# A change to a kernel

A Trainium2 kernel in raw Bass. Each change is traced through the code before it is run; then its result is given, and at the end why.

## The inputs

The reference program's inputs, by name, type and shape:

~~~text
L0_attn_x: float32 [32, 256, 128]
L0_attn_W_in: float32 [128, 256]
L0_attn_b_in: float32 [256]
L0_attn_basis_real: float32 [256, 8]
L0_attn_basis_imag: float32 [256, 8]
L0_attn_ln_w: float32 [16]
L0_attn_ln_b: float32 [16]
L0_attn_theta: float32 [8]
L0_attn_omega: float32 [8]
L0_attn_sigma: float32 [8]
L0_attn_W_sp: float32 [8, 256]
L0_attn_b_sp: float32 [256]
L0_attn_W_g: float32 [256, 256]
L0_attn_b_g: float32 [256]
L0_attn_W_out: float32 [256, 128]
L0_attn_b_out: float32 [128]
L0_attn_norm_w: float32 [128]
L0_attn_norm_b: float32 [128]
L0_ffn_Wq: float32 [128, 128]
L0_ffn_Wk: float32 [128, 128]
L0_ffn_Wv: float32 [128, 128]
L0_ffn_Wo: float32 [128, 128]
L0_ffn_g1: float32 [128]
L0_ffn_b1: float32 [128]
L0_ffn_g2: float32 [128]
L0_ffn_b2: float32 [128]
L0_ffn_Wg: float32 [128, 8]
L0_ffn_W1: float32 [8, 128, 64]
L0_ffn_W2: float32 [8, 64, 128]
~~~

## The kernel

This version passes the check below. Parts that the changes do not touch are left out, as marked.

~~~python
from contextlib import ExitStack
import concourse.bass as bass
from concourse import mybir
F32 = mybir.dt.float32
BF16 = mybir.dt.bfloat16
U32 = mybir.dt.uint32
ALU = mybir.AluOpType
ACT = mybir.ActivationFunctionType
AX_X = mybir.AxisListType.X
EPS = 1e-5
P = 128
HEADS = 16
GROUP = 4
GROUPS = HEADS // GROUP
ORDER = [8 * u + 2 * j + o for u in range(HEADS // 8) for o in range(2) for j in range(GROUP)]
SPAN = 16
TERMS = ((0, 0), (0, 1), (1, 0), (0, 2), (2, 0), (1, 1))
PART_ROW = 32
SHIFT_ROW = PART_ROW + 8 * len(TERMS)
STACK_ROWS = SHIFT_ROW + 2
UNROLL = 4
WEIGH_AT = (7, 10, 12)
P_RING = 8
GATE_COLS = 96
class Batch:
    def __init__(self, turn, offset):
        self.turn, self.offset = turn, offset
    def ago(self, n):
        return Batch(self.turn, self.offset - n)
    def past(self, n):
        return self.turn is not None or self.offset >= n
    def turnof(self, n):
        return self.offset % n
    def index(self):
        return self.offset if self.turn is None else self.turn * UNROLL + self.offset
class Count:
    def __init__(self, sem, per, every=1):
        self.sem, self.per, self.every = sem, per, every
    def at(self, b, n=None):
        value = self.per * (b.offset // self.every) + (self.per if n is None else n)
        assert value > 0
        if b.turn is None:
            return value
        return b.turn * (self.per * (UNROLL // self.every)) + value
def build(nc, x, W_in, b_in, W_sp_bias, W_g, b_g, W_out, b_out, norm_w, norm_b,
          Wq, Wk, Wv, Wo, g1, b1, g2, b2, Wgate, W1, W2, out):
    B, T, D = x.shape
    TT = T // P
    DIN = W_in.shape[1]
    FB = DIN // P
    DK = D // HEADS
    E, _, EH = W1.shape
    HB = E * EH // P
    EPB = P // EH
    N = T
    assert D == P and TT == 2 and DIN == 2 * P and DK == 8 and EPB == 2 and E == 8
    SCALE = float(DK) ** -0.5
    with ExitStack() as ctx:
        def sb(name, shape, dt=F32):
            return ctx.enter_context(nc.sbuf_tensor(name, shape, dt))
        def bank(name):
            return ctx.enter_context(nc.psum_tensor(name, [P, 512], F32))
        def sem(name):
            return ctx.enter_context(nc.semaphore(name))
        def count(name, per, every=1):
            if every == 1:
                return Count(sem(name), per)
            return [Count(sem(f"{name}{k}"), per, every) for k in range(every)]
# ... lines 69 to 71 left out
        w_in = sb("w_in", [P, DIN])
        w_inT = sb("w_inT", [P, FB, P])
        w_g = sb("w_g", [P, FB, DIN])
        b_in_c = sb("b_in_c", [P, FB])
        b_g_c = sb("b_g_c", [P, FB])
        b_sp_c = sb("b_sp_c", [P, FB])
# ... lines 78 to 110 left out
        L = sb("L", [P, 2, TT, D])
        Lb = sb("Lb", [P, TT, D])
        xb = sb("xb", [P, 2, TT, D])
        LT = sb("LT", [P, N])
        th = sb("th", [P, FB, N])
        sg = sb("sg", [P, FB, N])
# ... lines 117 to 138 left out
        k_stack = [sb(f"k_stack{k}", [STACK_ROWS, HEADS, N], BF16) for k in range(4)]
# ... lines 140 to 167 left out
        mix_wide = sb("mix_wide", [P, HB, N])
        hid = sb("hid", [P, 2, HB, N])
        hidw = sb("hidw", [P, HB, N])
        ob = sb("ob", [P, TT, D])
        mix_dram = nc.dram_tensor("mix_dram", [E, N], F32, kind="Internal").ap()
        bank_s = [bank(f"bank_s{k}") for k in range(2)]
        bank_m = [bank(f"bank_m{k}") for k in range(2)]
        bank_o = bank("bank_o")
        bank_a = bank("bank_a")
        bank_c = bank("bank_c")
        bank_d = bank("bank_d")
        carrier = sem("carrier")
        s_load_mix = sem("s_load_mix")
        s_load = sem("s_load")
        s_const = sem("s_const")
        s_zero = sem("s_zero")
        s_set = sem("s_set")
        s_copied = sem("s_copied")
        s_fold_v = sem("s_fold_v")
        s_fold_p = sem("s_fold_p")
        x_in = count("x_in", 16, 2)
        st1 = count("st1", TT)
        mv1_ok = count("mv1_ok", TT)
        ve1_ok = count("ve1_ok", 1)
        rstd1_ok = count("rstd1_ok", 1)
        L_ok = count("L_ok", TT)
        Lb_ok = count("Lb_ok", 1)
        xb_ok = count("xb_ok", 1)
        LT_up = count("LT_up", 1)
        LT_ok = count("LT_ok", 1)
        z_up = count("z_up", 1)
        th_ok = count("th_ok", FB)
        sg_ok = count("sg_ok", 1)
        gT_ok = count("gT_ok", FB)
        o_up = count("o_up", 1)
        r_ok = count("r_ok", 1)
        st2 = count("st2", TT)
        mv2_ok = count("mv2_ok", TT)
        ve2_ok = count("ve2_ok", 1)
        rstd2_ok = count("rstd2_ok", 1)
        a_ok = count("a_ok", TT)
        x1_ok = count("x1_ok", 2)
        st3 = count("st3", TT)
        mv3_ok = count("mv3_ok", TT)
        ve3_ok = count("ve3_ok", 2)
# ... lines 213 to 226 left out
        low_ok = count("low_ok", 1)
        stacked = count("stacked", 16 * 2 * len(TERMS), 2)
        m_up = count("m_up", HEADS)
        m_ok = count("m_ok", HEADS)
# ... lines 231 to 276 left out
        TURNS = (B - 4 - LOOP0) // UNROLL
        AFTER = LOOP0 + UNROLL * TURNS
        LAST = B + 3
        def slots(eng, slot):
            def batches(s, turn=None):
                def at(ahead):
                    b = s + ahead
                    return Batch(turn, b) if turn is not None or 0 <= b < B else None
                return at
            for s in range(FIRST, LOOP0):
                slot(batches(s))
            with eng.Fori(0, TURNS) as turn:
                for u in range(UNROLL):
                    slot(batches(LOOP0 + u, turn))
            for s in range(AFTER, LAST):
                slot(batches(s))
        def carry(eng, b):
            if b.turn is not None:
                eng.sem_inc(carrier, 1)
        def v_places(k):
            two = v_one[:, k, :, :, :].rearrange("p t h c -> p (t h c)").rearrange("p (u q c) -> p u q c", q=4, c=SPAN)
            return two[:, :, 0:4:3, :]
        block = ctx.enter_context(nc.Block())
        @block.sync
        def _(eng):
            def row(v):
                return v.rearrange("(o n) -> o n", o=1).broadcast_to([P, v.shape[0]])
            def cols(v):
                return v.rearrange("(c p) -> p c", p=P)
            def slot(at):
# ... lines 307 to 355 left out
            def store(b):
                eng.wait_ge(ob_ok.sem, ob_ok.at(b))
                carry(eng, b)
                eng.dma_start(out[b.index(), :, :].rearrange("(t p) d -> p t d", p=P), ob[:, :, :])\
                   .then_inc(o_out.sem, 16)
            def load_x(b):
                k = b.turnof(2)
                if b.past(2):
                    eng.wait_ge(xb_ok.sem, xb_ok.at(b.ago(2)))
                    carry(eng, b)
                    eng.wait_ge(L_ok.sem, L_ok.at(b.ago(2)))
                    carry(eng, b)
                eng.dma_start(xin[:, k, :, :], x[b.index(), :, :].rearrange("(t p) d -> p t d", p=P))\
                   .then_inc(x_in[k].sem, 16)
            def stack_up(b, part):
                for t, pair in enumerate(TERMS):
                    for which, stack in enumerate((q_stack[b.turnof(4)], k_stack[b.turnof(4)])):
                        if pair[which] == part:
                            row = PART_ROW + DK * t
                            eng.dma_start(stack[row:row + DK, :, :], parts[:, part, which, :])\
                               .then_inc(stacked[b.turnof(2)].sem, 16)
            def shift(b, half):
                k4, k2 = b.turnof(4), b.turnof(2)
                eng.wait_ge(mlo_ok.sem, mlo_ok.at(b, half + 1))
                carry(eng, b)
                eng.wait_ge(mhi_ok.sem, mhi_ok.at(b, half + 1))
                carry(eng, b)
                if b.past(4):
                    eng.wait_ge(s_up.sem, s_up.at(b.ago(4)))
                    carry(eng, b)
                hs = slice(half * (HEADS // 2), (half + 1) * (HEADS // 2))
                eng.dma_start(q_stack[k4][SHIFT_ROW:SHIFT_ROW + 1, hs, :], max_hi[:, half, :])\
                   .then_inc(shift_in[half][k2].sem, 16)
                eng.dma_start(q_stack[k4][SHIFT_ROW + 1:SHIFT_ROW + 2, hs, :], max_lo[:, half, :])\
                   .then_inc(shift_in[half][k2].sem, 16)
            mix_loads = [
                (w_in[:, :], W_in), (w_g[:, :, :], W_g.rearrange("(j p) n -> p j n", p=P)),
                (b_in_c[:, :], cols(b_in)), (b_g_c[:, :], cols(b_g)), (b_sp_c[:, :], cols(W_sp_bias)),
                (w_out[:, :, :], W_out.rearrange("(j p) n -> p j n", p=P)),
                (b_out_r[:, :], row(b_out)), (norm_w_r[:, :], row(norm_w)), (norm_b_r[:, :], row(norm_b)),
            ]
            loads = [
                (w_qkv[:, 0, :], Wq), (w_qkv[:, 1, :], Wk), (w_qkv[:, 2, :], Wv), (w_o[:, :], Wo),
                (g1_c[:, :], cols(g1)), (b1_c[:, :], cols(b1)), (g2_c[:, :], cols(g2)), (b2_c[:, :], cols(b2)),
                (w_gate[:, :], Wgate), (w_1[:, :, :], W1.rearrange("e d h -> d e h")),
                (w_2[:, :, :], W2.rearrange("(j o) h d -> (o h) j d", o=EPB)),
            ]
            assert (len(mix_loads), len(loads)) == (MIX_LOADS, LOADS)
            load_x(Batch(None, 0))
            for to, of in mix_loads:
                eng.dma_start(to, of, allow_slow_non_contiguous=True).then_inc(s_load_mix, 16)
            for to, of in loads:
                eng.dma_start(to, of, allow_slow_non_contiguous=True).then_inc(s_load, 16)
            eng.wait_ge(s_set, 2)
            copies = 0
            for stack in k_stack + q_stack[1:]:
                eng.dma_start(stack[0:PART_ROW, :, :], q_stack[0][0:PART_ROW, :, :]).then_inc(s_copied, 16)
                copies += 1
            for stack in k_stack[1:]:
                eng.dma_start(stack[SHIFT_ROW:STACK_ROWS, :, :], k_stack[0][SHIFT_ROW:STACK_ROWS, :, :])\
                   .then_inc(s_copied, 16)
                copies += 1
# ... lines 418 to 421 left out
        def _(eng):
# ... lines 423 to 428 left out
            eng.iota(iota_e[:, :], pattern=[[1, E]], base=0, channel_multiplier=0,
                     allow_small_or_imprecise_dtypes=True).then_inc(s_const, 1)
            eng.wait_ge(s_const, 4)
            eng.memset(v_one[:, :, :, :, :], 0.0).then_inc(s_zero, 1)
# ... lines 433 to 436 left out
            assert SET_POOL == 6
            eng.wait_ge(s_load_mix, 16 * MIX_LOADS)
            def wide(v):
                return v[:, :].rearrange("p (o d) -> p o d", o=1).broadcast_to([P, TT, D])
            def slot(at):
                b = at(3)
                if b:
# ... lines 444 to 451 left out
                    for t in range(TT):
                        eng.tensor_scalar(a[:, t, :], r[:, b.turnof(2), t, :], mv2[:, t, 0:1], rstd2[:, t:t + 1],
                                          ALU.subtract, ALU.mult).then_inc(a_ok.sem, 1)
                b = at(4)
                if b:
# ... lines 457 to 477 left out
                if b:
                    k = b.turnof(2)
                    eng.wait_ge(a_ok.sem, a_ok.at(b))
                    if b.past(1):
                        eng.wait_ge(x1_ok.sem, x1_ok.at(b.ago(1)))
                    eng.tensor_tensor(aw[:, :, :], a[:, :, :], wide(norm_w_r), ALU.mult).then_inc(x1_ok.sem, 1)
                    eng.wait_ge(x1_ok.sem, x1_ok.at(b, 1))
                    eng.wait_ge(xb_ok.sem, xb_ok.at(b))
                    if b.past(2):
                        eng.wait_ge(kept.sem, kept.at(b.ago(2)))
                        eng.wait_ge(L3_ok.sem, L3_ok.at(b.ago(2)))
                        eng.wait_ge(n3_ok.sem, n3_ok.at(b.ago(2)))
                    eng.tensor_tensor(x1[:, k, :, :], aw[:, :, :], xb[:, k, :, :], ALU.add)\
                       .then_inc(x1_ok.sem, 1)
                b = at(4)
                if b:
                    k = b.turnof(2)
                    eng.wait_ge(L_ok.sem, L_ok.at(b))
                    if b.past(1):
                        eng.wait_ge(r_ok.sem, r_ok.at(b.ago(1)))
                    eng.tensor_tensor(Lb[:, :, :], L[:, k, :, :], wide(b_out_r), ALU.add)\
                       .then_inc(Lb_ok.sem, 1)
                b = at(2)
                if b:
                    eng.wait_ge(mid_ok.sem, mid_ok.at(b))
                    if b.past(1):
                        eng.wait_ge(stacked[b.ago(1).turnof(2)].sem, stacked[b.ago(1).turnof(2)].at(b.ago(1)))
                    eng.tensor_tensor(parts[:, 2, :, :], rest[:, :, :], parts[:, 1, :, :], ALU.subtract)\
                       .then_inc(low_ok.sem, 1)
                b = at(4)
                if b:
                    eng.wait_ge(th_ok.sem, th_ok.at(b))
                    if b.past(1):
                        eng.wait_ge(gT_ok.sem, gT_ok.at(b.ago(1)))
                    carry(eng, b)
                    eng.tensor_scalar(sg[:, :, :], th[:, :, :], 0.5, 0.5, ALU.mult, ALU.add)\
                       .then_inc(sg_ok.sem, 1)
                b = at(3)
                if b:
                    k = b.turnof(2)
                    eng.wait_ge(ve3_ok.sem, ve3_ok.at(b))
                    if b.past(2):
                        eng.wait_ge(n3_ok.sem, n3_ok.at(b.ago(2)))
                        eng.wait_ge(L3_ok.sem, L3_ok.at(b.ago(2)))
                    eng.tensor_tensor(rstd3[:, k, :, :].rearrange("p k t -> p (k t)"),
                                      ve3[:, :, :].rearrange("p k t -> p (k t)"), minus_half[:, 0:2 * TT],
                                      ALU.pow).then_inc(rstd3_ok.sem, 1)
                b = at(-3)
                if b:
# ... lines 527 to 530 left out
                    for t in range(TT):
                        ts = slice(t * P, (t + 1) * P)
                        eng.tensor_tensor(hidw[:, :, ts], hid[:, b.turnof(2), :, ts], mix_wide[:, :, ts], ALU.mult)\
                           .then_inc(hw_ok.sem, 1)
                b = at(2)
                if b:
                    k, k4 = b.turnof(2), b.turnof(4)
                    eng.wait_ge(rstd3_ok.sem, rstd3_ok.at(b))
                    if b.past(1):
                        eng.wait_ge(L3c_ok.sem, L3c_ok.at(b.ago(1)))
                    carry(eng, b)
                    for t in range(TT):
                        eng.tensor_scalar(L3[:, t, :], x1[:, k, t, :], mv3[:, k, t, 0:1],
                                          rstd3[:, k, 0, t:t + 1], ALU.subtract, ALU.mult).then_inc(L3_ok.sem, 1)
                    if b.turn is None and b.offset == 0:
                        eng.wait_ge(s_fold_v, FOLD_V)
                    eng.wait_ge(L3_ok.sem, L3_ok.at(b))
                    if b.past(4):
                        eng.wait_ge(x2_ok.sem, x2_ok.at(b.ago(4)))
                    eng.tensor_tensor(L3c[:, k4, :, :], L3[:, :, :], wide(c_row), ALU.add).then_inc(L3c_ok.sem, 1)
                b = at(-1)
                if b:
# ... lines 553 to 561 left out
                    eng.tensor_tensor(x12[:, k4, :, :], x1_kept[:, k4, :, :], x2[:, b.turnof(2), :, :],
                                      ALU.add).then_inc(x12_ok.sem, 1)
            slots(eng, slot)
        @block.scalar
        def _(eng):
            def slot(at):
                for h in range(HEADS):
# ... lines 569 to 600 left out
                    if b and h == 6:
                        eng.wait_ge(z_up.sem, z_up.at(b))
                        if b.past(1):
                            eng.wait_ge(sg_ok.sem, sg_ok.at(b.ago(1)))
                        if b.turn is None and b.offset == 0:
                            eng.wait_ge(s_fold_v, FOLD_MIX)
                        for f in range(FB):
                            eng.activation(th[:, f, :], bank_a[:, f * N:(f + 1) * N], ACT.Tanh,
                                           bias=b_z_half[:, f:f + 1], scale=0.5).then_inc(th_ok.sem, 1)
                    b = at(-2)
                    if b and h == 13:
                        eng.wait_ge(mwT_up.sem, mwT_up.at(b))
                        if b.past(1):
                            eng.wait_ge(mw_out.sem, mw_out.at(b.ago(1)))
                        eng.activation(mix_wT[:, :], bank_d[0:E * TT, 0:P], ACT.Copy).then_inc(mwT_ok.sem, 1)
                    b = at(3)
                    if b and h == 12:
# ... lines 618 to 622 left out
                    if b and h == 14:
                        eng.wait_ge(qk_up.sem, qk_up.at(b))
                        if b.turn is None and b.offset == 0:
                            eng.wait_ge(s_fold_v, FOLD_V)
                        if b.past(1):
                            eng.wait_ge(rest_ok.sem, rest_ok.at(b.ago(1)))
# ... lines 629 to 633 left out
                    if b and h == 1:
                        eng.wait_ge(n4T_up.sem, n4T_up.at(b))
                        if b.past(2):
                            eng.wait_ge(h_up.sem, h_up.at(b.ago(2)))
                        eng.activation(n4T[:, b.turnof(2), :], bank_d[:, 0:N], ACT.Copy).then_inc(n4T_ok.sem, 1)
                    if b and h in (5, 7):
                        j0 = h - 5
# ... lines 641 to 675 left out
            def max_high(b, half):
                eng.wait_ge(mT_up.sem, mT_up.at(b, half + 1))
                if b.past(1):
                    eng.wait_ge(shift_in[half][b.turnof(2) ^ 1].sem, shift_in[half][b.turnof(2) ^ 1].at(b.ago(1)))
                eng.activation(max_hi[:, half, :], bank_c[0:HEADS // 2 * TT, 0:P], ACT.Copy).then_inc(mhi_ok.sem, 1)
            def turn_copy(b, u):
                eng.wait_ge(pv_up.sem, pv_up.at(b, 2 * u + 2))
                if b.past(1):
                    eng.wait_ge(tok_up.sem, tok_up.at(b.ago(1)))
                eng.activation(oT[:, u, :], bank_o[:, u * N:(u + 1) * N], ACT.Copy).then_inc(oT_ok.sem, 1)
            slots(eng, slot)
        @block.vector
        def _(eng):
            steps = [0]
            def folded(ins):
                steps[0] += 1
                ins.then_inc(s_fold_v, 1)
            eng.memset(q_stack[0][0:PART_ROW, :, :].bitcast(U32), 0).then_inc(s_set, 1)
            eng.memset(k_stack[0][64:STACK_ROWS, :, :].bitcast(F32), TWO_ONES).then_inc(s_set, 1)
            def fold_turned():
                eng.wait_ge(s_load_mix, 16 * MIX_LOADS)
                eng.wait_ge(s_fold_p, 1)
                folded(eng.tensor_copy(w_inT[:, :, :].rearrange("p j n -> p (j n)"), bank_a[:, 0:DIN]))
                assert steps[0] == FOLD_TURNED
            def fold_mix():
                eng.wait_ge(s_fold_p, 2)
                folded(eng.tensor_copy(w_z[:, :], bank_d[:, 0:DIN]))
                eng.wait_ge(s_fold_p, 3)
                folded(eng.tensor_tensor(b_z[:, :], bank_c[:, 0:FB], b_g_c[:, :], ALU.add))
                eng.wait_ge(s_fold_v, steps[0])
                folded(eng.tensor_scalar(b_z_half[:, :], b_z[:, :], 0.5, None, ALU.mult))
                for j in range(FB):
                    folded(eng.tensor_scalar(w_outs[:, j, :], w_out[:, j, :], b_sp_c[:, j:j + 1], None, ALU.mult))
                assert steps[0] == FOLD_MIX
            def fold_gains():
                eng.wait_ge(s_load, 16 * LOADS)
                eng.wait_ge(s_const, 4)
                for w in range(3):
                    to = w_qkvs[:, w, :]
                    of = w_qkv[:, w, :]
                    if w < 2:
                        of = of.rearrange("p (h d) -> p d h", d=DK)
                        to = to.rearrange("p (d h) -> p d h", d=DK)
                    folded(eng.tensor_scalar(to, of, g1_c[:, 0:1], SCALE if w == 0 else 1.0, ALU.mult, ALU.mult))
                folded(eng.tensor_scalar(w_1s[:, :], w_1[:, :, :].rearrange("p e h -> p (e h)"), g2_c[:, 0:1], None,
                                         ALU.mult))
                folded(eng.memset(w_gates[:, E:GATE_COLS], 0.0))
                folded(eng.tensor_scalar(w_gates[:, 0:E], w_gate[:, :], g2_c[:, 0:1], None, ALU.mult))
                folded(eng.tensor_scalar(b2_wide[:, :], ones[:, :], b2_c[:, 0:1], None, ALU.mult))
                for w in range(2):
                    folded(eng.tensor_scalar(x1[:, 0, w, :].rearrange("p (d h) -> p d h", d=DK),
                                             w_qkv[:, w, :].rearrange("p (h d) -> p d h", d=DK), 1.0, None,
                                             ALU.mult))
                assert steps[0] == FOLD_READY
            def fold_columns():
                eng.wait_ge(s_fold_p, 4)
                folded(eng.tensor_copy(b_v[:, :], bank_d[:, 0:1]))
                eng.wait_ge(s_fold_v, steps[0])
                folded(eng.tensor_scalar(b_v_wide[:, :], ones[:, :], b_v[:, 0:1], None, ALU.mult))
                assert steps[0] == FOLD_V_WIDE
                folded(eng.tensor_scalar(b_qk[:, 0:1], bank_c[:, 0:1], SCALE, None, ALU.mult))
                folded(eng.tensor_copy(b_qk[:, 1:2], bank_c[:, 1:2]))
                folded(eng.tensor_copy(b_1[:, :], bank_c[:, 2:2 + HB]))
            def fold_rows():
                eng.wait_ge(s_fold_p, 5)
                folded(eng.tensor_copy(c_row[:, :], bank_s[0][:, 0:D]))
                folded(eng.tensor_copy(b_gate_r[:, :], bank_s[0][:, D:D + E]))
                assert steps[0] == FOLD_V
                eng.wait_ge(s_fold_v, FOLD_V)
            def stats(src, st, st_ok):
                for t in range(TT):
                    eng.bn_stats(st[:, t, :], src[:, t, :]).then_inc(st_ok.sem, 1)
            def moments(st, st_ok, mv, ok, b):
                for t in range(TT):
                    eng.wait_ge(st_ok.sem, st_ok.at(b, t + 1))
                    carry(eng, b)
                    eng.bn_aggr(mv[:, t, :], st[:, t, :]).then_inc(ok.sem, 1)
            def centred(to, src, mv, rs, ok, b):
                for t in range(TT):
                    eng.tensor_scalar(to[:, t, :], src[:, t, :], mv[:, t, 0:1], rs[:, t:t + 1],
                                      ALU.subtract, ALU.mult).then_inc(ok.sem, 1)
            def epsilon(ve, mv, ok, mv_ok, read, b):
                if b.past(1):
                    eng.wait_ge(read.sem, read.at(b.ago(1)))
                eng.wait_ge(mv_ok.sem, mv_ok.at(b))
                eng.tensor_scalar(ve[:, :], mv[:, :, 1], EPS, None, ALU.add).then_inc(ok.sem, 1)
            def slot(at):
                for h in range(HEADS):
# ... lines 764 to 770 left out
                    if b:
                        if h == 4:
# ... lines 773 to 778 left out
                            eng.tensor_tensor(on[:, :, :, :].rearrange("p t h d -> p (t h) d"),
                                              tok[:, :, :, 0:DK].rearrange("p t h d -> p (t h) d"),
                                              r_sum[:, :, :].rearrange("p t (h o) -> p (t h) o", o=1)
                                              .broadcast_to([P, TT * HEADS, DK]), ALU.mult).then_inc(on_ok.sem, 1)
                        if h == 9:
                            eng.wait_ge(att_up.sem, att_up.at(b))
                            eng.wait_ge(L3c_ok.sem, L3c_ok.at(b))
                            if b.past(2):
                                eng.wait_ge(n4_ok.sem, n4_ok.at(b.ago(2)))
                                eng.wait_ge(x12_ok.sem, x12_ok.at(b.ago(2)))
                            eng.tensor_tensor(x2[:, b.turnof(2), :, :].rearrange("p t d -> p (t d)"),
                                              bank_c[:, 0:TT * D],
                                              L3c[:, b.turnof(4), :, :].rearrange("p t d -> p (t d)"), ALU.add)\
                               .then_inc(x2_ok.sem, 1)
                    b = at(4)
                    if b:
                        k = b.turnof(2)
                        if h == 8:
                            eng.wait_ge(sg_ok.sem, sg_ok.at(b))
                            if b.past(1):
                                eng.wait_ge(o_up.sem, o_up.at(b.ago(1)))
                            for f in range(FB):
                                eng.scalar_tensor_tensor(gT[:, f, :], bank_a[:, f * N:(f + 1) * N], b_z[:, f:f + 1],
                                                         sg[:, f, :], ALU.add, ALU.mult).then_inc(gT_ok.sem, 1)
                        if h == 10:
                            eng.wait_ge(o_up.sem, o_up.at(b))
                            eng.wait_ge(Lb_ok.sem, Lb_ok.at(b))
                            if b.past(2):
                                eng.wait_ge(a_ok.sem, a_ok.at(b.ago(2)))
                            eng.tensor_tensor(r[:, k, :, :].rearrange("p t d -> p (t d)"), bank_a[:, 0:TT * D],
                                              Lb[:, :, :].rearrange("p t d -> p (t d)"), ALU.add)\
                               .then_inc(r_ok.sem, 1)
                    b = at(-3)
                    if b and h == 15:
                        eng.wait_ge(y_up.sem, y_up.at(b))
                        eng.wait_ge(x12_ok.sem, x12_ok.at(b))
                        if b.past(1):
                            eng.wait_ge(o_out.sem, o_out.at(b.ago(1)))
                        eng.tensor_tensor(ob[:, :, :].rearrange("p t d -> p (t d)"), bank_d[:, 0:TT * D],
                                          x12[:, b.turnof(4), :, :].rearrange("p t d -> p (t d)"), ALU.add)\
                           .then_inc(ob_ok.sem, 1)
                    b = at(-2)
                    if b and h == 3:
# ... lines 822 to 824 left out
                        for t in range(TT):
                            ins = eng.tensor_tensor(gate[:, t, :], bank_d[:, t * GATE_COLS:t * GATE_COLS + E],
                                                    b_gate_r[:, :], ALU.add)
                        ins.then_inc(gate_ok.sem, 1)
                    b = at(4)
# ... lines 830 to 839 left out
                    if b:
# ... lines 841 to 844 left out
                        eng.tensor_reduce(neg_max[:, b.turnof(2), h, :],
                                          bank_m[h % 2][:, :].rearrange("p (t n) -> p t n", t=TT), AX_X, ALU.max,
                                          negate=True).then_inc(m_ok.sem, 1)
                    b = at(-2)
                    if b:
                        if h == 10:
# ... lines 851 to 854 left out
                            for t in range(TT):
                                for n in range(2):
                                    eng.tensor_scalar(pick[:, n, t, :], iota_e[:, :], top_atf[:, t, n:n + 1],
                                                      prob2[:, n, t:t + 1], ALU.is_equal, ALU.mult)\
                                       .then_inc(pick_ok.sem, 1)
                        if h == 11:
                            eng.wait_ge(pick_ok.sem, pick_ok.at(b))
                            if b.past(1):
                                eng.wait_ge(mwT_up.sem, mwT_up.at(b.ago(1)))
                            eng.tensor_tensor(mix_w[:, :, :].rearrange("p e t -> p t e"), pick[:, 0, :, :], pick[:, 1, :, :], ALU.add)\
                               .then_inc(mw_ok.sem, 1)
                    b = at(4)
                    if b and b.turn is None and b.offset == 0:
                        if h == 1:
                            fold_turned()
                        if h == 2:
                            fold_mix()
                        if h == 3:
                            fold_gains()
                        if h == 8:
                            fold_columns()
                        if h == 11:
                            fold_rows()
                    if b:
                        k = b.turnof(2)
                        if h == 0:
                            if b.past(1):
                                eng.wait_ge(ve1_ok.sem, ve1_ok.at(b.ago(1)))
                                eng.wait_ge(L_ok.sem, L_ok.at(b.ago(1)))
                            moments(stats1, st1, mv1, mv1_ok, b)
                            epsilon(ve1, mv1, ve1_ok, mv1_ok, rstd1_ok, b)
                        if h == 13:
                            if b.past(1):
                                eng.wait_ge(ve2_ok.sem, ve2_ok.at(b.ago(1)))
                                eng.wait_ge(a_ok.sem, a_ok.at(b.ago(1)))
# ... lines 890 to 893 left out
                    if b:
# ... lines 895 to 903 left out
                        if h == 7:
                            if b.past(1):
                                eng.wait_ge(rstd3_ok.sem, rstd3_ok.at(b.ago(1)))
                            eng.wait_ge(mv3_ok.sem, mv3_ok.at(b))
                            eng.tensor_scalar(ve3[:, 0, :], mv3[:, k, :, 1], EPS, None, ALU.add)\
                               .then_inc(ve3_ok.sem, 1)
                            eng.tensor_scalar(ve3[:, 1, :], mv3[:, k, :, 1], 1.0 + EPS, EPS * EPS, ALU.mult, ALU.add)\
# ... lines 911 to 940 left out
                    if b:
                        if h == 3:
                            eng.wait_ge(gate_ok.sem, gate_ok.at(b))
                            carry(eng, b)
                            for t in range(TT):
                                eng.max(top[:, t, :], gate[:, t, :]).then_inc(top_ok.sem, 1)
                        if h == 4:
                            for t in range(TT):
                                eng.wait_ge(top_ok.sem, top_ok.at(b, t + 1))
                                carry(eng, b)
                                eng.max_index(top_at[:, t, :], top[:, t, :], gate[:, t, :]).then_inc(at_ok.sem, 1)
                            if b.past(1):
# ... lines 953 to 960 left out
                        if h == 6:
                            eng.wait_ge(eg_ok.sem, eg_ok.at(b))
                            eng.tensor_scalar(denom[:, :], e_gap[:, :], 1.0, None, ALU.add).then_inc(den_ok.sem, 1)
                            eng.wait_ge(den_ok.sem, den_ok.at(b))
                            eng.reciprocal(prob2[:, 0, :], denom[:, :]).then_inc(p1_ok.sem, 1)
                        if h == 7:
                            eng.wait_ge(p1_ok.sem, p1_ok.at(b))
                            eng.tensor_tensor(prob2[:, 1, :], prob2[:, 0, :], e_gap[:, :], ALU.mult)\
                               .then_inc(p2_ok.sem, 1)
            def max_low(b, half):
                eng.wait_ge(mhi_ok.sem, mhi_ok.at(b, half + 1))
                if b.past(1):
                    eng.wait_ge(shift_in[half][b.turnof(2) ^ 1].sem, shift_in[half][b.turnof(2) ^ 1].at(b.ago(1)))
                eng.tensor_tensor(max_lo[:, half, :], bank_c[0:HEADS // 2 * TT, 0:P], max_hi[:, half, :],
                                  ALU.subtract).then_inc(mlo_ok.sem, 1)
            slots(eng, slot)
        @block.tensor
        def _(eng):
            eng.wait_ge(s_load_mix, 16 * MIX_LOADS)
            eng.wait_ge(s_const, 4)
            for j in range(FB):
                ins = eng.transpose(bank_a[:, j * P:(j + 1) * P], w_in[:, j * P:(j + 1) * P], ident[:, :])
            ins.then_inc(s_fold_p, 1)
            eng.wait_ge(s_fold_v, FOLD_TURNED)
            for j in range(FB):
                ins = eng.matmul(bank_d[:, 0:DIN], w_inT[:, j, :], w_g[:, j, :], start=(j == 0), stop=(j == FB - 1))
            ins.then_inc(s_fold_p, 1)
            for f in range(FB):
                for j in range(FB):
                    ins = eng.matmul(bank_c[:, f:f + 1], w_g[:, j, f * P:(f + 1) * P], b_in_c[:, j:j + 1],
                                     start=(j == 0), stop=(j == FB - 1))
            ins.then_inc(s_fold_p, 1)
            def fold_columns():
                eng.wait_ge(s_fold_v, FOLD_READY)
                ins = eng.matmul(bank_d[:, 0:1], w_qkv[:, 2, :], b1_c[:, 0:1], start=True, stop=True)
                for w in range(2):
                    ins = eng.matmul(bank_c[:, w:w + 1], x1[:, 0, w, :], b1_c[:, 0:1], start=True, stop=True)
                for j in range(HB):
                    ins = eng.matmul(bank_c[:, 2 + j:3 + j],
                                     w_1[:, :, :].rearrange("p e h -> p (e h)")[:, j * P:(j + 1) * P],
                                     b2_c[:, 0:1], start=True, stop=True)
                ins.then_inc(s_fold_p, 1)
            def fold_rows():
                eng.wait_ge(s_fold_v, FOLD_V_WIDE)
                ins = eng.matmul(bank_s[0][:, 0:D], b_v_wide[:, :], w_o[:, :], start=True, stop=True)
                ins = eng.matmul(bank_s[0][:, D:D + E], b2_wide[:, :], w_gate[:, :], start=True, stop=True)
                ins.then_inc(s_fold_p, 1)
            def slot(at):
                for h in range(HEADS):
                    b = at(0)
                    if b:
# ... lines 1012 to 1016 left out
                        for t in range(TT):
                            ins = eng.matmul(bank_s[h % 2][:, t * N:(t + 1) * N],
                                             k_stack[k][:, ORDER[h], t * P:(t + 1) * P], q_stack[k][:, ORDER[h], :],
                                             start=True, stop=True)
                        ins.then_inc(s_up.sem, 1)
                    b = at(1)
# ... lines 1023 to 1062 left out
                    b = at(1)
                    if b and h == 10:
                        turn_max(b, 0)
                    b = at(-1)
                    if b and h == 8:
                        eng.wait_ge(onT_ok.sem, onT_ok.at(b))
                        for t in range(TT):
                            ins = eng.matmul(bank_c[:, t * D:(t + 1) * D], onT[:, t * P:(t + 1) * P], w_o[:, :],
                                             start=True, stop=True)
                        ins.then_inc(att_up.sem, 1)
                    b = at(4)
                    if b and b.turn is None and b.offset == 0:
                        if h == 7:
                            fold_columns()
                        if h == 10:
                            fold_rows()
                    if b:
                        k = b.turnof(2)
                        if h == 3:
                            eng.wait_ge(L_ok.sem, L_ok.at(b))
                            LT_free(b, at)
                            for t in range(TT):
                                ins = eng.transpose(bank_a[:, t * P:(t + 1) * P], L[:, k, t, :], ident[:, :])
                            ins.then_inc(LT_up.sem, 1)
                        if h == 5:
                            eng.wait_ge(LT_ok.sem, LT_ok.at(b))
                            if b.turn is None and b.offset == 0:
                                eng.wait_ge(s_fold_v, FOLD_TURNED + 1)
                            for f in range(FB):
                                ins = eng.matmul(bank_a[:, f * N:(f + 1) * N], w_z[:, f * P:(f + 1) * P], LT[:, :],
                                                 start=True, stop=True)
                            ins.then_inc(z_up.sem, 1)
                        if h == 9:
                            eng.wait_ge(gT_ok.sem, gT_ok.at(b))
                            for t in range(TT):
                                for f in range(FB):
                                    ins = eng.matmul(bank_a[:, t * D:(t + 1) * D], gT[:, f, t * P:(t + 1) * P],
                                                     w_outs[:, f, :], start=(f == 0), stop=(f == FB - 1))
                            ins.then_inc(o_up.sem, 1)
                    b = at(3)
# ... lines 1103 to 1177 left out
            def LT_free(b, at):
                if b.past(2):
                    eng.wait_ge(v_ok.sem, v_ok.at(b.ago(2)))
                elif b.past(1):
                    eng.wait_ge(r_ok.sem, r_ok.at(b.ago(1)))
# ... lines 1183 to 1201 left out
                if not odd:
                    if b.past(1) or g // 2 > 0:
                        eng.wait_ge(oT_ok.sem, oT_ok.at(b, g // 2))
                for t in range(TT):
                    for j in range(GROUP):
                        h = GROUP * g + j
                        ins = eng.matmul(bank_o[32 * j:32 * (j + 1), u * N:(u + 1) * N],
                                         v_one[:, k, t, ORDER[h], :], probs[:, h % P_RING, t, :],
                                         start=(not odd and t == 0), stop=(odd and t == TT - 1))
                ins.then_inc(pv_up.sem, 1)
            slots(eng, slot)
TWO_ONES = 1.0 + 0x3F80 / 2 ** 23
MIX_LOADS = 9
LOADS = 11
FOLD_TURNED = 1
FOLD_MIX = 6
FOLD_READY = 15
FOLD_V_WIDE = 17
FOLD_V = 22
SET_POOL = 6
_INS = ["L0_attn_x", "L0_attn_W_in", "L0_attn_b_in", "L0_attn_b_sp", "L0_attn_W_g", "L0_attn_b_g", "L0_attn_W_out",
        "L0_attn_b_out", "L0_attn_norm_w", "L0_attn_norm_b", "L0_ffn_Wq", "L0_ffn_Wk", "L0_ffn_Wv", "L0_ffn_Wo",
        "L0_ffn_g1", "L0_ffn_b1", "L0_ffn_g2", "L0_ffn_b2", "L0_ffn_Wg", "L0_ffn_W1", "L0_ffn_W2"]
def kernel(**inputs):
    import numpy as _np
# ... lines 1227 to 1231 left out
    for name in _INS:
        v = _np.ascontiguousarray(inputs[name])
        arrays[f"in_{name}_dram"] = v
        args.append(nc.dram_tensor(f"in_{name}_dram", v.shape, _mybir.dt.from_np(v.dtype), kind="ExternalInput").ap())
    shape = inputs["L0_attn_x"].shape
    args.append(nc.dram_tensor("out_0_dram", shape, _mybir.dt.float32, kind="ExternalOutput").ap())
# ... lines 1238 to 1241 left out
~~~

## The check

Each version is built for the chip and then run in the instruction-level simulator with its race detector on. The run must end, and the outputs must be finite and agree with the reference within bounds. A version can fail by a data race, a semaphore race, a deadlock, NaN or inf, wrong values, a read of memory that it has not written, or a refusal by the build. The simulator fills memory that was never written with NaN and refuses most reads of bytes that still belong to an earlier tile.

## Change 1, to the kernel above

~~~diff
--- before.py
+++ after.py
@@ -177,6 +177,7 @@
         bank_c = bank("bank_c")
         bank_d = bank("bank_d")
         carrier = sem("carrier")
+        s_load_z = sem("s_load_z")
         s_load_mix = sem("s_load_mix")
         s_load = sem("s_load")
         s_const = sem("s_const")
@@ -197,7 +198,7 @@
         LT_ok = count("LT_ok", 1)
         z_up = count("z_up", 1)
         th_ok = count("th_ok", FB)
-        sg_ok = count("sg_ok", 1)
+        sg_ok = count("sg_ok", FB)
         gT_ok = count("gT_ok", FB)
         o_up = count("o_up", 1)
         r_ok = count("r_ok", 1)
@@ -388,9 +389,11 @@
                    .then_inc(shift_in[half][k2].sem, 16)
                 eng.dma_start(q_stack[k4][SHIFT_ROW + 1:SHIFT_ROW + 2, hs, :], max_lo[:, half, :])\
                    .then_inc(shift_in[half][k2].sem, 16)
+            z_loads = [
+                (w_in[:, :], W_in), (w_g[:, :, :], W_g.rearrange("(j p) n -> p j n", p=P)), (b_in_c[:, :], cols(b_in)),
+            ]
             mix_loads = [
-                (w_in[:, :], W_in), (w_g[:, :, :], W_g.rearrange("(j p) n -> p j n", p=P)),
-                (b_in_c[:, :], cols(b_in)), (b_g_c[:, :], cols(b_g)), (b_sp_c[:, :], cols(W_sp_bias)),
+                (b_g_c[:, :], cols(b_g)), (b_sp_c[:, :], cols(W_sp_bias)),
                 (w_out[:, :, :], W_out.rearrange("(j p) n -> p j n", p=P)),
                 (b_out_r[:, :], row(b_out)), (norm_w_r[:, :], row(norm_w)), (norm_b_r[:, :], row(norm_b)),
             ]
@@ -400,7 +403,9 @@
                 (w_gate[:, :], Wgate), (w_1[:, :, :], W1.rearrange("e d h -> d e h")),
                 (w_2[:, :, :], W2.rearrange("(j o) h d -> (o h) j d", o=EPB)),
             ]
-            assert (len(mix_loads), len(loads)) == (MIX_LOADS, LOADS)
+            assert (len(z_loads), len(mix_loads), len(loads)) == (Z_LOADS, MIX_LOADS, LOADS)
+            for to, of in z_loads:
+                eng.dma_start(to, of, allow_slow_non_contiguous=True).then_inc(s_load_z, 16)
             load_x(Batch(None, 0))
             for to, of in mix_loads:
                 eng.dma_start(to, of, allow_slow_non_contiguous=True).then_inc(s_load_mix, 16)
@@ -506,12 +511,13 @@
                        .then_inc(low_ok.sem, 1)
                 b = at(4)
                 if b:
-                    eng.wait_ge(th_ok.sem, th_ok.at(b))
                     if b.past(1):
                         eng.wait_ge(gT_ok.sem, gT_ok.at(b.ago(1)))
-                    carry(eng, b)
-                    eng.tensor_scalar(sg[:, :, :], th[:, :, :], 0.5, 0.5, ALU.mult, ALU.add)\
-                       .then_inc(sg_ok.sem, 1)
+                    for f in range(FB):
+                        eng.wait_ge(th_ok.sem, th_ok.at(b, f + 1))
+                        carry(eng, b)
+                        eng.tensor_scalar(sg[:, f, :], th[:, f, :], 0.5, 0.5, ALU.mult, ALU.add)\
+                           .then_inc(sg_ok.sem, 1)
                 b = at(3)
                 if b:
                     k = b.turnof(2)
@@ -691,16 +697,14 @@
                 steps[0] += 1
                 ins.then_inc(s_fold_v, 1)
             eng.memset(q_stack[0][0:PART_ROW, :, :].bitcast(U32), 0).then_inc(s_set, 1)
-            eng.memset(k_stack[0][64:STACK_ROWS, :, :].bitcast(F32), TWO_ONES).then_inc(s_set, 1)
             def fold_turned():
-                eng.wait_ge(s_load_mix, 16 * MIX_LOADS)
                 eng.wait_ge(s_fold_p, 1)
                 folded(eng.tensor_copy(w_inT[:, :, :].rearrange("p j n -> p (j n)"), bank_a[:, 0:DIN]))
                 assert steps[0] == FOLD_TURNED
             def fold_mix():
-                eng.wait_ge(s_fold_p, 2)
+                eng.wait_ge(s_fold_p, 3)
                 folded(eng.tensor_copy(w_z[:, :], bank_d[:, 0:DIN]))
-                eng.wait_ge(s_fold_p, 3)
+                eng.wait_ge(s_load_mix, 16 * MIX_LOADS)
                 folded(eng.tensor_tensor(b_z[:, :], bank_c[:, 0:FB], b_g_c[:, :], ALU.add))
                 eng.wait_ge(s_fold_v, steps[0])
                 folded(eng.tensor_scalar(b_z_half[:, :], b_z[:, :], 0.5, None, ALU.mult))
@@ -708,6 +712,7 @@
                     folded(eng.tensor_scalar(w_outs[:, j, :], w_out[:, j, :], b_sp_c[:, j:j + 1], None, ALU.mult))
                 assert steps[0] == FOLD_MIX
             def fold_gains():
+                eng.memset(k_stack[0][64:STACK_ROWS, :, :].bitcast(F32), TWO_ONES).then_inc(s_set, 1)
                 eng.wait_ge(s_load, 16 * LOADS)
                 eng.wait_ge(s_const, 4)
                 for w in range(3):
@@ -794,10 +799,11 @@
                     if b:
                         k = b.turnof(2)
                         if h == 8:
-                            eng.wait_ge(sg_ok.sem, sg_ok.at(b))
                             if b.past(1):
                                 eng.wait_ge(o_up.sem, o_up.at(b.ago(1)))
+                            eng.wait_ge(th_ok.sem, th_ok.at(b))
                             for f in range(FB):
+                                eng.wait_ge(sg_ok.sem, sg_ok.at(b, f + 1))
                                 eng.scalar_tensor_tensor(gT[:, f, :], bank_a[:, f * N:(f + 1) * N], b_z[:, f:f + 1],
                                                          sg[:, f, :], ALU.add, ALU.mult).then_inc(gT_ok.sem, 1)
                         if h == 10:
@@ -865,16 +871,14 @@
                                .then_inc(mw_ok.sem, 1)
                     b = at(4)
                     if b and b.turn is None and b.offset == 0:
-                        if h == 1:
-                            fold_turned()
                         if h == 2:
                             fold_mix()
                         if h == 3:
                             fold_gains()
-                        if h == 8:
+                        if h == 15:
                             fold_columns()
-                        if h == 11:
-                            fold_rows()
+                    if b and b.turn is None and b.offset == 1 and h == 4:
+                        fold_rows()
                     if b:
                         k = b.turnof(2)
                         if h == 0:
@@ -973,22 +977,23 @@
                     eng.wait_ge(shift_in[half][b.turnof(2) ^ 1].sem, shift_in[half][b.turnof(2) ^ 1].at(b.ago(1)))
                 eng.tensor_tensor(max_lo[:, half, :], bank_c[0:HEADS // 2 * TT, 0:P], max_hi[:, half, :],
                                   ALU.subtract).then_inc(mlo_ok.sem, 1)
+            fold_turned()
             slots(eng, slot)
         @block.tensor
         def _(eng):
-            eng.wait_ge(s_load_mix, 16 * MIX_LOADS)
+            eng.wait_ge(s_load_z, 16 * Z_LOADS)
             eng.wait_ge(s_const, 4)
             for j in range(FB):
                 ins = eng.transpose(bank_a[:, j * P:(j + 1) * P], w_in[:, j * P:(j + 1) * P], ident[:, :])
-            ins.then_inc(s_fold_p, 1)
-            eng.wait_ge(s_fold_v, FOLD_TURNED)
-            for j in range(FB):
-                ins = eng.matmul(bank_d[:, 0:DIN], w_inT[:, j, :], w_g[:, j, :], start=(j == 0), stop=(j == FB - 1))
             ins.then_inc(s_fold_p, 1)
             for f in range(FB):
                 for j in range(FB):
                     ins = eng.matmul(bank_c[:, f:f + 1], w_g[:, j, f * P:(f + 1) * P], b_in_c[:, j:j + 1],
                                      start=(j == 0), stop=(j == FB - 1))
+            ins.then_inc(s_fold_p, 1)
+            eng.wait_ge(s_fold_v, FOLD_TURNED)
+            for j in range(FB):
+                ins = eng.matmul(bank_d[:, 0:DIN], w_inT[:, j, :], w_g[:, j, :], start=(j == 0), stop=(j == FB - 1))
             ins.then_inc(s_fold_p, 1)
             def fold_columns():
                 eng.wait_ge(s_fold_v, FOLD_READY)
@@ -1072,10 +1077,10 @@
                         ins.then_inc(att_up.sem, 1)
                     b = at(4)
                     if b and b.turn is None and b.offset == 0:
-                        if h == 7:
+                        if h == 10:
                             fold_columns()
-                        if h == 10:
-                            fold_rows()
+                    if b and b.turn is None and b.offset == 1 and h == 0:
+                        fold_rows()
                     if b:
                         k = b.turnof(2)
                         if h == 3:
@@ -1211,7 +1216,8 @@
                 ins.then_inc(pv_up.sem, 1)
             slots(eng, slot)
 TWO_ONES = 1.0 + 0x3F80 / 2 ** 23
-MIX_LOADS = 9
+Z_LOADS = 3
+MIX_LOADS = 6
 LOADS = 11
 FOLD_TURNED = 1
 FOLD_MIX = 6
~~~

### Trace

**Step 1. Hunks in order.**
- New semaphore `s_load_z`.
- `sg_ok` per batch goes from 1 to FB = 2.
- `w_in`, `w_g`, `b_in_c` move to `z_loads`; six loads stay in `mix_loads`.
- `z_loads` issue first, on `s_load_z`.
- GpSimd writes `sg` per f, waiting on `th_ok.at(b, f + 1)`.
- VectorE: `k_stack[0]` memset and the `s_load_mix` wait leave the prologue and `fold_turned`; `fold_mix` waits `s_fold_p` 3, then `s_load_mix`.
- The memset (`s_set`) enters `fold_gains`.
- `gT` waits `th_ok.at(b)` and per-f `sg_ok`; reads `bank_a`.
- VectorE `fold_columns` moves to batch 0, h 15; `fold_rows` to batch 1, h 4 (`bank_c`, `bank_d`, `bank_s[0]`).
- `fold_turned()` runs before `slots`.
- TensorE waits `s_load_z`; the `bank_c` group now precedes the `bank_d` group.
- TensorE `fold_columns` moves to batch 0, h 10; `fold_rows` to batch 1, h 0.
- `Z_LOADS = 3`, `MIX_LOADS = 6`.

**Step 2. Loads.** 3 + 6 = 9, and the assert holds. TensorE reads `w_in`, `w_g`, `b_in_c` after `s_load_z` ≥ 48, the full total, so all three have landed. VectorE reads `b_g_c`, `w_out`, `b_sp_c` after `s_load_mix` ≥ 96, also the full total. `fold_turned` reads only `bank_a`, guarded by `s_fold_p` ≥ 1, so its dropped wait was not needed.

**Step 3. Prologue counts.** `s_fold_p`: 1 = transposes, 2 = `bank_c` (bias), 3 = `bank_d` (`w_z`). `fold_mix` waits 3 before reading `bank_d`. The Trainium skill, page "TensorE: Matmul & The Clock Gate", states that matmuls start and end in program order, so 3 also covers `bank_c`. The `folded` order is unchanged: turned 1, mix 2 to 6, gains 7 to 15, columns 16 to 20, rows 21 to 22. All asserts hold. In `bank_c` the f = 0 group closes before f = 1 starts, so the `start` flags do not clash.

**Step 4. The sg split, FB = 2.** For batch 0 GpSimd waits `th_ok` ≥ 1, writes `sg[:, 0]`, waits ≥ 2, writes `sg[:, 1]`. For batch n the waits are 2n + 1 and 2n + 2; in the loop `turn * 8` is added. ScalarE's wait `sg_ok.at(b.ago(1))` is now 2n, both halves, before `th` is rewritten. Could VectorE read `bank_a` at `sg_ok` ≥ 2n + 1 while ScalarE still reads the f = 1 half of that bank? The added `eng.wait_ge(th_ok.sem, th_ok.at(b))` needs 2n + 2 and removes that bank conflict. The overwrite of `sg` stays behind `gT_ok.at(b.ago(1))`.

**Step 5. Register waits in the loop.** `carry` follows only some waits; VectorE's passing h == 8 block has none. The new VectorE block has `o_up`, `th_ok`, `sg_ok` before the first instruction and one wait before the second. The h == 9 `x2` block also stacks several waits before one instruction, which proves nothing for this block. What the builder demands here the Trainium skill does not say, so a refusal remains a small open risk.

**Step 6. The late memset and `s_set`.** Call A the slot where `at(4)` is batch 0, and B the next. The sync queue does `eng.wait_ge(s_set, 2)` after issuing all loads and before its slots. The second increment now comes at VectorE slot A, h 3. Does VectorE need anything the sync queue issues later? It needs `x` of batch 0, `s_load_z` and `s_load_mix`, all issued before that wait. If the statistics for batch 1 were taken before A/h 3, they would need `load_x(1)` and close a cycle. Those lines (830 to 839, 307 to 355) are left out. The printed `moments` at h 0 use `st1` of batch 0 only. Both increments come from VectorE and the wait is the full 2.

**Step 7. TensorE `fold_columns`, A/h 10.** It waits `FOLD_READY` = 15, reached at VectorE A/h 3. It writes `bank_d[:, 0:1]` and `bank_c[:, 0:2+HB]`, with HB = 4. The earlier readers of those banks are steps 2 and 3 of `s_fold_v`, covered by 15. It reads `x1[:, 0]` as scratch. GpSimd writes `x1[:, 0]` for batch 0 after `a_ok`, behind `r_ok`, behind `o_up` of A/h 9. In the passing code `fold_columns` (h 7) came before that `o_up`. Now it comes after, so the old chain no longer covers the read.

**Step 8. Following `x1[:, 0]`.** The GpSimd write `eng.tensor_tensor(x1[:, k, :, :], aw, xb[:, k], ALU.add)` for batch 0 waits `a_ok`, `x1_ok` and `xb_ok`. `a` needs `rstd2` and `mv2`. `mv2` comes from VectorE at A/h 13, and the `epsilon` for it follows there. VectorE waits `s_fold_p` ≥ 4 only at A/h 15, after h 13. So the path r (h 10), moments (h 13), `rstd2`, `a`, `aw`, `x1` contains no printed wait on TensorE's `s_fold_p` = 4. In the old code VectorE `fold_columns` at h 8 also preceded h 10.

GpSimd program order may add an edge. In slot B the `a` block (`at(3)`) is first, and the `x1` block precedes `Lb`, `sg` and `rstd3` of that slot. Between them lie lines 457 to 477, left out, with an `at(4)` block for batch 1. Printed lines show `rstd1` and `xb` are not made elsewhere, and a block there for batch 1 could wait on `ve1_ok`, which VectorE raises at B/h 0, after A/h 15. The `epsilon(ve1, ...)` at B/h 0 follows `fold_columns`, which began with `eng.wait_ge(s_fold_p, 4)`. `L[:, k]` of batch 1 is waited on just after the `x1` block, and `L` needs `rstd1` of batch 1, hence `ve1_ok` at B/h 0. The only unprinted GpSimd `at(4)` place before it is 457 to 477. A `pow` like the printed `rstd3` one, placed there, would order the `x1` write after `s_fold_p` = 4. The deciding lines are left out; the printed structure fits an edge but does not show it.

**Step 9. `fold_rows`.** TensorE B/h 0 waits 17, raised in VectorE A/h 15, which needs only TensorE A/h 10: no cycle. VectorE reads `bank_s[0]` at B/h 4 after `s_fold_p` ≥ 5, and `FOLD_V` = 22 is reached there. The waits on `FOLD_V` outside VectorE's own `fold_rows` are ScalarE h 14 and GpSimd `at(2)` of batch 0. The ScalarE wait stands after `b = at(3)` and under `b.offset == 0`, so it is slot B/h 14, after B/h 4. Scores write `bank_s[0]` at `at(0)`, after `q` and `k`, which sit behind that wait.

**Step 10. `bank_c` and `bank_d` reuse.** VectorE reads both at A/h 15. The printed later writers belong to `at(1)` and negative offsets, several slots on. The `at(3)` TensorE work of slot B (1103 to 1177) is left out, but all of slot B follows TensorE's B/h 0 wait for 17, which covers the `bank_d` read (step 16). The `bank_c` reads are steps 18 to 20. A later `bank_c` write for batch 0 depends on `x1` statistics from VectorE in slot B, after A/h 15 in queue order.

**Step 11. Weighing.** No fault is certain on the printed lines. The riskiest new access is TensorE's read of `x1[:, 0, w, :]` at A/h 10 against GpSimd's batch 0 write; it is closed if GpSimd first waits on VectorE work behind `eng.wait_ge(s_fold_p, 4)`, and is a data race otherwise. Next come the `s_set` cycle of step 6 and the `bank_c` reuse. The `bank_a` conflict is closed by the added `th_ok.at(b)` wait. The forecast is a pass, with a data race the likeliest alternative.

Verdict before the run: it passes the check (chance of passing: 62 in 100).

### Result

The version passed the check.

## Why change 1 passed

A near version failed with a data race:

~~~text
PsumBankConflict: PSUM bank conflict (core 0): DVE READ(bank_a) and the earlier Activation READ(bank_a) both use PSUM bank 5, partitions 0-31, and nothing orders them: the earlier instruction is Activation instruction #3 and engine DVE is only synchronized with Activation instructions through #2.
Prior Instruction I-1560 : ACT Activation out=[dt.float32@th_set+256:[[512, 128], [1, 256]]] in=[dt.float32@bank_a_set+256:[[512, 128], [1, 256]], dt.float32@b_z_half_set+1:[[2, 128], [1, 1]], 0.5, 0] func=ActivationFunctionType.Tanh  update:S[th_ok]++1
[cut]
~~~

From that version to this one:

~~~diff
--- before.py
+++ after.py
@@ -802,4 +802,5 @@
                             if b.past(1):
                                 eng.wait_ge(o_up.sem, o_up.at(b.ago(1)))
+                            eng.wait_ge(th_ok.sem, th_ok.at(b))
                             for f in range(FB):
                                 eng.wait_ge(sg_ok.sem, sg_ok.at(b, f + 1))
~~~

The easiest place to break was VectorE's h == 8 block. The rule comes from the Trainium skill, page "PSUM — Partial Sum Buffer": two engines on one bank × quadrant at once collide, reads against reads included, even on disjoint columns. The message agrees.

Both halves of z lie in `bank_a`, read as `bank_a[:, f * N:(f + 1) * N]` with N = 256. In the passing kernel `sg_ok.at(b)` was enough, because the single `sg` write followed `th_ok.at(b)`, which counts both Tanh activations. After the split, `sg_ok.at(b, f + 1)` with f = 0 implies only `th_ok` ≥ 2n + 1 for batch n. That leaves the f = 1 Tanh unordered against VectorE's first `gT` read.

The near version shows this gap. The prior instruction I-1560 is the Tanh reading `bank_a_set+256` with `b_z_half_set+1`, which is f = 1. DVE is synchronized only through #2, one short of #3. The DVE read is not printed; it is likely the f = 0 `scalar_tensor_tensor`.

The added `eng.wait_ge(th_ok.sem, th_ok.at(b))` needs 2n + 2, which is 2 for batch 0, so both ScalarE reads of the bank finish first. Neither version was run on a chip.

The trace in hindsight. Step 4 decided it: it named the `bank_a` conflict and the `th_ok.at(b)` wait at 2n + 2.

Step 7 is right in "with HB = 4". `EPB == 2` gives EH = 64, so HB = 8 × 64 / 128 = 4 and the count stands; the step's numbers hold.

Steps 6, 8, 9 and 10 rested on left-out lines; Step 8 guessed a GpSimd `pow` there. Step 11 ranked the `x1[:, 0]` scratch read above `bank_a`.

The pass settles, for the simulator only: the build accepted the new waits (Step 5), no `s_set` cycle arose (Step 6), and no race was reported on `x1[:, 0]` or `bank_c`. The ordering line for `x1` is not printed.

To carry over. When a whole-tile step is split into per-part semaphore counts, recheck every engine that reads a PSUM bank behind that semaphore. A partial count may cover the data it needs but not another engine's remaining read of the same bank.
